# A change to a kernel

A Trainium2 kernel in raw Bass. Each change is traced through the code before it is run; then its result is given, and at the end why.

## The inputs

From the reference program:

~~~python
kernel_name = 'mk_conv_preact_d4_conv_nchw512_r2_b0df36'
~~~

The reference program's inputs, by name, type and shape:

~~~text
x: float32 [2, 256, 32, 32]
L0_conv_dw_w: float32 [256, 1, 3, 3]
L0_conv_dw_b: float32 [256]
L0_conv_ln_g: float32 [256]
L0_conv_ln_b: float32 [256]
L0_conv_off_w: float32 [256, 288]
L0_conv_off_b: float32 [288]
L0_conv_mask_w: float32 [256, 144]
L0_conv_mask_b: float32 [144]
L0_conv_in_w: float32 [256, 256]
L0_conv_in_b: float32 [256]
L0_conv_out_w: float32 [256, 256]
L0_conv_out_b: float32 [256]
L1_conv_w_pw1: float32 [512, 256]
L1_conv_w_pw2: float32 [256, 512]
L1_conv_star_scale: float32 [1]
L1_conv_star_bias: float32 [1]
L1_conv_rw_fc1_w: float32 [128, 256, 1, 1]
L1_conv_rw_fc1_b: float32 [128]
L1_conv_rw_conv_w: float32 [128, 128, 1, 1]
L1_conv_rw_conv_b: float32 [128]
L1_conv_rw_fc2_w: float32 [2048, 128, 1, 1]
L1_conv_rw_fc2_b: float32 [2048]
L1_conv_sp_fc1_w: float32 [128, 256, 3, 3]
L1_conv_sp_fc1_b: float32 [128]
L1_conv_sp_fc2_w: float32 [2048, 128, 3, 3]
L1_conv_sp_fc2_b: float32 [2048]
L1_conv_complex_weights: float32 [32, 17, 4, 2]
L1_conv_spatial_weights: float32 [32, 32, 4]
L2_conv_w_qkv: float32 [768, 256]
L2_conv_w_dw: float32 [768, 1, 5, 5]
L2_conv_w_pw: float32 [768, 8, 1, 1]
L2_conv_w_proj: float32 [256, 512]
L2_conv_bn_gamma: float32 [256]
L2_conv_bn_beta: float32 [256]
L2_conv_bn_mean: float32 [256]
L2_conv_bn_var: float32 [256]
L3_conv_dw_w: float32 [256, 1, 3, 3]
L3_conv_dw_b: float32 [256]
L3_conv_bn1_g: float32 [256]
L3_conv_bn1_b: float32 [256]
L3_conv_bn1_m: float32 [256]
L3_conv_bn1_v: float32 [256]
L3_conv_pw_w: float32 [256, 256, 1, 1]
L3_conv_pw_b: float32 [256]
L3_conv_bn2_g: float32 [256]
L3_conv_bn2_b: float32 [256]
L3_conv_bn2_m: float32 [256]
L3_conv_bn2_v: float32 [256]
~~~

## The kernel

This version passes the check below. Parts that the changes do not touch are left out, as marked.

~~~python
from contextlib import ExitStack
from itertools import groupby
import numpy as np
import concourse.bass as bass
from concourse import mybir
F32 = mybir.dt.float32
I32 = mybir.dt.int32
BF16 = mybir.dt.bfloat16
ALU = mybir.AluOpType
ACT = mybir.ActivationFunctionType
AX = mybir.AxisListType
B, C, H, W = 2, 256, 32, 32
PIX = H * W
P = 128
HALVES = C // P
COLS = B * PIX
# ... lines 17 to 21 left out
XX = W // 2
# ... lines 23 to 25 left out
XG = XX * GH
NPT = K2 * XG
ND = 5
MED, NF = 2 * C, 4
KM = MED // P
WT = 8
TILES = B * WT
# ... lines 33 to 72 left out
class Steps:
    def __init__(self, engine, sem):
        self.engine, self.sem, self.n = engine, sem, 0
    def add(self, ins):
        ins.then_inc(self.sem, 1)
        self.n += 1
        return self.n
# ... lines 80 to 82 left out
    def upto(self, n):
        self.engine.wait_ge(self.sem, n)
# ... lines 85 to 93 left out
def mixer_kernel(nc, x_in, out, w, xpad_dram, general_dram):
    cv_at, cv_n = channel_columns()
    with ExitStack() as ctx:
# ... lines 97 to 101 left out
        def words(at, n):
            assert at + n <= arena_words, (at, n)
            return arena[:, at:at + n]
# ... lines 105 to 108 left out
        X = take(HALVES * COLS).rearrange("p (h b q) -> p h b q", h=HALVES, b=B)
        Z = take(HALVES * B * HP * HP).rearrange("p (i y x) -> p i y x", y=HP, x=HP)
# ... lines 111 to 115 left out
        small = take(512)
# ... lines 117 to 120 left out
        Xi = X.rearrange("p h b (y x) -> p (h b) y x", y=H)
        def z_inner(i):
            return Z[:, i, PAD:PAD + H, PAD:PAD + W]
        st = small[:, 0:48].rearrange("p (i c s) -> p i c s", i=4, c=2)
        mv = small[:, 48:56].rearrange("p (i s) -> p i s", s=2)
        gq = small[:, 56:64].rearrange("p (s i) -> p s i", s=2)
        gm = small[:, 64:72].rearrange("p (s i) -> p s i", s=2)
        gvar, gsd, grs, gt, gnb = (small[:, 72 + 4 * j:76 + 4 * j] for j in range(5))
        amax, amax_all, within = (small[:, 92 + j:93 + j] for j in range(3))
        beyond = small[:, 95:96].bitcast(I32)
# ... lines 131 to 136 stand in the diff
        s_const, s_w0 = sem("consts_loaded"), sem("l0_weights_loaded")
        s_gn_stats, s_gn_means, s_gn_var = sem("gn_stats"), sem("gn_group_means"), sem("gn_var")
        s_gn_sd, s_gn_coef, s_z = sem("gn_sd"), sem("gn_coef"), sem("z_padded_written")
        s_zc = sem("z_unpadded_written")
        s_zb = sem("z_border_zero")
        s_x_new = sem("x_updated")
        s_dve, s_pool = sem("dve_steps"), sem("pool_steps")
        s_out = sem("output_stored")
# ... lines 145 to 153 stand in the diff
        Zc = words(o, HALVES * COLS).rearrange("p (i q) -> p i q", q=PIX)
        OM = words(o, XX * NOM).rearrange("p (x o) -> p x o", o=NOM); o += XX * NOM
        mask = words(o, 2 * NPT).rearrange("p (h k g) -> p h k g", h=2, k=K2); o += 2 * NPT
        mask_x = mask.rearrange("p h k (x g) -> p h k x g", g=GH)
        amax_part = small[:, 444:448]
        OMn = OM.rearrange("p x o -> p (x o)").rearrange("p (m x g) -> p m x g", x=XX, g=GH)
        wd_at = o
        o += ND * ND * XG
        hats1_y = words(o, 3 * NPT).rearrange("p (a k g) -> p a k g", a=3, k=K2); o += 3 * NPT
# ... lines 163 to 167 left out
        s_taps, s_dwt, s_act0 = sem("dw_tap_matrices"), sem("dw_by_tensor"), sem("last_image_padded_then_dw_sums_evacuated")
        s_dwp, s_dwa = sem("dw_tap_products"), sem("dw_tap_products_added")
        g1cm = words(r1, HALVES * COLS).rearrange("p (h x q) -> p h x q", h=HALVES, x=XX)
# ... lines 171 to 176 left out
        hats1_x = OM.rearrange("p x o -> p (x o)")[:, XX * NOM - 3 * NPT:].rearrange("p (a k g) -> p a k g", a=3, k=K2)
# ... lines 178 to 183 left out
        Wd1 = OM.rearrange("p x o -> p (x o)")[:, 0:ND * ND * XG].rearrange("p (i j g) -> p i j g", i=ND, j=ND)
        outT = words(r1, HALVES * COLS).rearrange("p (h x q) -> p h x q", h=HALVES, x=XX)
        s_xp, s_xpe = sem("xproj_ready"), sem("xproj_evacuated")
        s_shift = [sem(f"xproj_shifted_{j}") for j in range(4)]
# ... lines 188 to 197 left out
        s_wd = [sem(f"displacement_weights_{hf}") for hf in range(2)]
        s_pd, s_pp = sem("product_by_dve"), sem("product_by_pool")
        s_acc = sem("product_accumulated")
        s_outT, s_op, s_halo = sem("sampled_evacuated"), sem("out_projected"), sem("halo_columns")
# ... lines 202 to 214 left out
        pw2w = words(o, KM * C).rearrange("p (k c) -> p k c", k=KM); o += KM * C
# ... lines 216 to 223 left out
        V = [words(o + 4096 * b, 4096).rearrange("p (t c) -> p t c", t=WT) for b in range(B)]; o += 8192
# ... lines 225 to 228 left out
        U = [words(o + 4096 * b, 4096).rearrange("p (t c) -> p t c", t=WT) for b in range(B)]; o += 8192
# ... lines 230 to 233 left out
        racc = small[:, 322:326]
# ... lines 235 to 238 left out
        s_w1, s_w1b, s_craw = sem("l1_weights_loaded"), sem("l1_late_weights"), sem("l1_spectra_loaded")
# ... lines 240 to 244 left out
        s_uo = [sem(f"bounce_out_{b}") for b in range(B)]
# ... lines 246 to 277 left out
        vkm = words(o, 1024).rearrange("p (s b g m) -> p s b g m", s=2, b=B, g=2); o += 1024
        denw = words(o, 256).rearrange("p (s b g m) -> p s b g m", s=2, b=B, g=2); o += 256
# ... lines 280 to 282 left out
        padq = words(o, QKV_TILES * B * QROW * QROW).rearrange("p (t b y x) -> p t b y x", t=QKV_TILES, b=B, y=QROW); o += QKV_TILES * B * QROW * QROW
# ... lines 284 to 287 left out
        merged = flat[2].rearrange("p (s b g m) -> p s b g m", s=2, b=B, g=2)
        kacc = small[:, 370:386].rearrange("p (s g c) -> p s g c", s=2, g=2)
        ksum = small[:, 386:394].rearrange("p (s g b) -> p s g b", s=2, g=2)
        bnv, bnsd, bn_inv, bnt, bn_off = (small[:, 394 + 6 * j:400 + 6 * j] for j in range(5))
# ... lines 292 to 320 left out
        ATTEND = [(src, b, c, gr) for src in range(2) for b in range(B) for gr in range(2) for c in range(2)]
# ... lines 322 to 325 left out
        DVE_UNITS = [(t, b) for b in range(B) for t in DVE_TILES]
        pool_taps = [(t, a, b) for b in range(B) for a in range(TENSOR_TAPS[b][POOL_TILES[0]], K5) for t in POOL_TILES]
# ... lines 328 to 333 left out
        def tap_view(t, a, b):
            dy, dx = divmod(a, 5)
# ... lines 336 to 349 left out
        pk = small[:, 424:440].rearrange("p (a i) -> p a i", a=4)
        peaks = small[:, 444:446]
        dw3s = small[:, 480:498]
# ... lines 353 to 359 left out
        def tap3_view(i, tap):
            dy, dx = divmod(tap, 3)
# ... lines 362 to 372 left out
        for hf in range(HALVES):
            for j in ORDER:
                first = len(plan)
                shared = [n in POOL_PRODUCTS for n in range(first, first + ND)]
                turns = [sorted(range(ND), key=lambda p: shared[p]).index(p) for p in range(ND)]
                for i in turns if hf else range(ND):
# ... lines 379 to 382 left out
        dve_second = [(i, j) for j in ORDER for i in range(ND) if not by_pool[plan.index((1, j, i))]]
        second = {at: slot for slot, at in enumerate(dve_second)}
        def first_weight_at(slot):
            return divmod(slot + 16 if slot < PSUM_WEIGHTS else slot - PSUM_WEIGHTS, 4)
# ... lines 387 to 395 left out
        def shifted(hf, j, i):
            src = XSc[:, i:i + XX, hf * P:(hf + 1) * P] if j == 2 else XSd[:, j - (j > 2), i:i + XX, :]
            return src.rearrange("p x (g c) -> p x g c", c=CG)
        def product(eng, n):
            hf, j, i = plan[n]
            weight = weight_of(n).rearrange("p (x g) -> p x g", g=GH).unsqueeze(3).to_broadcast([P, XX, GH, CG])
            return eng.tensor_tensor(prods[n % NB].rearrange("p (x g c) -> p x g c", g=GH, c=CG),
                                     shifted(hf, j, i), weight, ALU.mult)
        def await_product_inputs(eng, n):
            hf, j, i = plan[n]
            if by_pool[n]:
                eng.wait_ge(s_wd[hf], 1)
            elif hf:
                eng.wait_ge(s_wd[1], second[i, j] // 4 + 2)
            elif n >= PSUM_WEIGHTS:
                eng.wait_ge(s_wd[0], n // 4 - 2)
            if j == 2:
                eng.wait_ge(s_halo, 32)
            else:
                eng.wait_ge(s_shift[j - (j > 2)], 64 * (hf + 1))
            if n >= NB:
                eng.wait_ge(s_acc, n - NB + 1)
        def tap_image(k, b, tap):
            dy, dx = divmod(tap, 3)
# ... lines 420 to 426 left out
        gen_dy, gen_dx = small[:, 440:441], small[:, 441:442]
# ... lines 428 to 449 left out
        def general_path(pool, g, any_beyond):
            with pool.If(any_beyond > 0):
                pool.wait_ge(s_mask, 1)
                pool.wait_ge(s_om, XX + 4)
# ... lines 454 to 456 left out
                blank = xpad_dram.rearrange("b y x c -> (b y x c)").rearrange("(n p q) -> n p q", p=P, q=XX * P)
# ... lines 458 to 460 left out
                for b in range(B):
                    for s_ in range(2):
                        rows = XSc[b * 64 + s_:(b + 1) * 64:2, PAD:PAD + XX, :]
                        g.dma_start(xpad_dram[b, REACH:REACH + H, REACH + XX * s_:REACH + XX * (s_ + 1), :], rows).then_inc(s_gen, 16)
# ... lines 465 to 469 left out
                for hf in range(HALVES):
# ... lines 471 to 478 left out
                    with pool.Fori(0, 2 * REACH) as i:
# ... lines 480 to 485 left out
                        with pool.Fori(0, 2 * REACH) as j:
# ... lines 487 to 492 left out
                            for b in range(B):
                                for s_ in range(2):
                                    src = xpad_dram[b, bass.ds(i, H), bass.ds(j + XX * s_, XX), hf * P:(hf + 1) * P]
# ... lines 496 to 498 left out
                            weight = gen_w[:, 0].rearrange("p (x g) -> p x g", g=GH).unsqueeze(3).to_broadcast([P, XX, GH, CG])
# ... lines 500 to 514 left out
        def _(sp):
            for i in range(4):
                h, b = divmod(i, 2)
                sp.dma_start(X[:, h, b, :], x_in[b, h * P:(h + 1) * P]).then_inc(s_x[i // 2], 16)
# ... lines 519 to 522 left out
            sp.dma_start(small[:, 96:103], w["small_consts"]).then_inc(s_const, 16)
# ... lines 524 to 529 left out
            sp.dma_start(outw, w["out_w"].rearrange("(k p) c -> p k c", p=P)).then_inc(s_w0, 16)
            sp.wait_ge(s_xpe, 8)
            sp.wait_ge(s_shz, 2)
            sp.dma_start(XSc[1::2, 0:PAD], XSc[0::2, XX:XX + PAD]).then_inc(s_halo, 16)
            sp.dma_start(XSc[0::2, PAD + XX:], XSc[1::2, PAD:2 * PAD]).then_inc(s_halo, 16)
            sp.wait_ge(s_halo, 32)
            for hf in range(HALVES):
                for a, j in enumerate(ORDER[1:]):
                    if hf:
                        sp.wait_ge(s_acc, ND * (a + 2))
                    d = 2 * (j - 2)
                    for b in range(B):
# ... lines 542 to 558 stand in the diff
                for t in range(WT):
                    sp.wait_ge(s_f1e, WT * b + t + 1)
                    sp.dma_start(w["bounce"][0, b, :, t, :], U[b][:, t, :]).then_inc(s_uo[b], 16)
            for b in range(B):
                sp.wait_ge(s_uo[b], 16 * WT)
                if b == 0:
                    sp.wait_ge(s_pw1, TILES)
                for t in range(WT):
                    rows = w["bounce"][0, b].rearrange("s w c -> (s w) c")[t * P:(t + 1) * P, :]
                    sp.dma_start(V[b][:, t, :], rows).then_inc(s_vi[WT * b + t], 16)
# ... lines 569 to 572 left out
            for b in range(B):
# ... lines 574 to 580 left out
            sp.wait_ge(s_x_new, 16)
# ... lines 582 to 586 left out
            sp.wait_ge(s_x_new, 24)
            sp.dma_start(pw3w, w["pw3_w"].rearrange("(k p) c -> p k c", p=P)).then_inc(s_w3, 16)
            for n, i in enumerate((0, 2, 1)):
                h, b = divmod(i, 2)
                sp.wait_ge(s_x_new, 24 + n + 1)
                sp.dma_start(out[b, h * P:(h + 1) * P], X[:, h, b, :]).then_inc(s_out, 16)
            for c in range(2):
                sp.wait_ge(s_x_new, 28 + c)
                sp.dma_start(out[1, P:2 * P, c * BANK:(c + 1) * BANK], X[:, 1, 1, c * BANK:(c + 1) * BANK]).then_inc(s_out, 16)
            sp.wait_ge(s_out, 80)
        @block.tensor
        def _(pe):
            def group_means(layer):
                pe.wait_ge(s_gn_stats, layer + 1)
                pe.matmul(psum[:, 7, 0:8], gmean, small[:, 56:64], start=True, stop=True).then_inc(s_gn_means, 1)
# ... lines 602 to 605 left out
            pe.wait_ge(s_act0, 1)
# ... lines 607 to 615 left out
            pe.wait_ge(s_zc, 4)
            pe.wait_ge(s_w0, 112)
            for n in range(8):
                if n < 4:
                    pe.wait_ge(s_act0, 2 if n < 2 else 3)
                else:
                    pe.wait_ge(s_xpe, n - 3)
                for u in range(2):
                    for k in range(HALVES):
                        lhs = Zc[:, 2 * k:2 * k + 2, :].rearrange("p b q -> p (b q)")[:, 2 * n + u::XX]
# ... lines 626 to 630 left out
            for t in TURN_ORDER:
                if t in XPROJ_BANKS:
                    pe.wait_ge(s_xpe, 5 + XPROJ_BANKS.index(t))
                for u in range(2):
                    for k in range(HALVES):
                        m = pe.transpose(psum[:, t, u * C + k * P:u * C + (k + 1) * P],
                                         x1cm[:, k, 2 * t + u::XX], ident)
                m.then_inc(s_x1t, 1)
            def turn_back(t):
                q, k = divmod(t, 2)
# ... lines 641 to 657 left out
            for t in range(2, XX):
# ... lines 659 to 666 left out
            pe.wait_ge(s_ome, XX)
# ... lines 668 to 675 left out
            for n in range(9):
                ky, kx = divmod(n, 3)
# ... lines 678 to 688 left out
                m.then_inc(s_wka, 1)
            pe.wait_ge(s_wd[0], 1)
            for n, (hf, j, i) in enumerate(plan):
                first, last = n % (ND * ND) == 0, n % (ND * ND) == ND * ND - 1
                if by_pool[n]:
                    pe.wait_ge(s_pp, upto_pool[n])
                else:
                    pe.wait_ge(s_pd, upto_dve[n])
                for xx in range(XX):
# ... lines 698 to 715 stand in the diff
            for c in range(CHUNKS):
                pe.wait_ge(s_fc1r, c + 1)
                pe.matmul(psum[:, 4 + c, :], convw, sr_act[:, c * BANK:(c + 1) * BANK], start=True, stop=True).then_inc(s_cv, 1)
            for i in range(TILES + 3):
                if i < TILES:
                    if i < 4:
                        pe.wait_ge(s_fc1r, i + 1)
                    else:
                        pe.wait_ge(s_pw1r, i - 3)
                    b, t = divmod(i, WT)
# ... lines 726 to 738 left out
            pe.wait_ge(s_w1b, 64)
# ... lines 740 to 746 left out
            for c in range(CHUNKS):
                b, yh = divmod(c, 2)
                for k in range(HALVES):
                    for tap in range(9):
                        dy, dx = divmod(tap, 3)
# ... lines 752 to 759 left out
            def spectrum(i):
                b, t = divmod(i, WT)
# ... lines 762 to 786 left out
            for n in range(KM * 4):
                km, r_ = divmod(n, 4)
                m = pe.transpose(psum[0:PARTS * NF, 4 + r_, km * P:(km + 1) * P], rparts[:, n].rearrange("p g f -> p (g f)"), ident)
            m.then_inc(s_rt, 1)
            def spatial_weight(i):
                b, t = divmod(i, WT)
# ... lines 793 to 797 left out
            for i in range(TILES + 1):
                if i < TILES:
                    b, t = divmod(i, WT)
# ... lines 801 to 826 left out
            for i in range(TILES + 1):
                if 2 <= i < TILES:
                    spatial_weight(i)
                if i >= 1:
                    n = i - 1
                    b, t = divmod(n, WT)
# ... lines 833 to 845 left out
                    if n % 4 == 3:
                        pe.wait_ge(s_o1e, n + 1)
                        pe.wait_ge(s_i2e, TILES)
                        for mh in range(HALVES):
                            j = n // 4 * 2 + mh
                            if j >= 4:
                                pe.wait_ge(s_x_new, 8 + j - 3)
                            for k in range(KM):
                                m = pe.matmul(psum[:, 4 + j % 4, :], pw2w[:, k, mh * P:(mh + 1) * P],
# ... lines 855 to 861 stand in the diff
                t, c = Q_ORDER[i // CHUNKS], i % CHUNKS
                if i >= 4:
                    pe.wait_ge(s_qp, i - 3)
                    pe.wait_ge(s_qf, i - 3)
                for k in range(HALVES):
                    m = pe.matmul(psum[:, i % 4, :], qkvw[:, k, t * P:(t + 1) * P], z2[:, k, c * BANK:(c + 1) * BANK],
                                  start=(k == 0), stop=(k == 1))
                m.then_inc(s_qkv, 1)
            def key_value_step(n):
# ... lines 871 to 889 left out
            def denominators(part):
                src, batches = (0, range(B)) if part == 0 else (1, [part - 1])
# ... lines 892 to 899 left out
            def merge_projection(m):
                src, b = divmod(m, 2)
# ... lines 902 to 924 left out
            def local_set(i):
# ... lines 926 to 935 left out
                dy, dx = divmod(tap, 5)
# ... lines 937 to 955 left out
            def project(i, ks):
                b, c, mh = i // 4, i // 2 % 2, i % 2
                if i in (2, 3):
                    pe.wait_ge(s_x_new, 16 + i - 1)
                for k in ks:
                    src, gr = divmod(k, 2)
                    m = pe.matmul(psum[:, proj_bank(i), :], merged[:, src, b, gr, mh * P:(mh + 1) * P],
# ... lines 963 to 1014 left out
            pe.wait_ge(s_x_new, 20)
# ... lines 1016 to 1034 left out
            for c in range(2):
                pe.wait_ge(s_att, 14 + 2 * c)
                for mh in range(HALVES):
                    project(4 + 2 * c + mh, (2, 3))
# ... lines 1039 to 1041 left out
            for n, i in enumerate(TENSOR_IMAGES3):
                pe.wait_ge(s_z, 8 + n)
                for tap in range(9):
                    dy, dx = divmod(tap, 3)
# ... lines 1046 to 1052 left out
            for b in range(B):
                pe.wait_ge(s_kept, 2 * (b + 1))
                for mh in range(HALVES):
                    for c in range(2):
                        for k in range(HALVES):
                            m = pe.matmul(psum[:, pw3_bank(b, mh) + c, :], pw3w[:, k, mh * P:(mh + 1) * P],
                                          h3[:, 2 * k + b, c * BANK:(c + 1) * BANK], start=(k == 0), stop=(k == 1))
                        if c == 1 or (b, mh) == (1, 1):
                            m.then_inc(s_pw3, 1)
        @block.vector
        def _(dve):
            v = nc.vector
            me = Steps(dve, s_dve)
            def moments(chunks):
                for i, c in chunks:
                    n = me.add(v.bn_stats(st[:, i, c, :], X.rearrange("p h b q -> p (h b) q")[:, i, c * BANK:(c + 1) * BANK]))
                return n
            ALL_CHUNKS = [(i, c) for i in range(4) for c in range(2)]
            def group_norm(layer, missing=ALL_CHUNKS):
# ... lines 1072 to 1078 stand in the diff
                v.tensor_copy(gq[:, 0, :], mv[:, :, 0]).then_inc(s_gn_stats, 1)
                if layer == 0:
                    dve.wait_ge(s_const, 80)
                    v.tensor_scalar(bnv, col("bn_v", 0, 6), GN_EPS, None, ALU.add).then_inc(s_bnv, 1)
                dve.wait_ge(s_gn_means, layer + 1)
                me.link(v.tensor_copy(small[:, 64:72], psum[:, 7, 0:8]))
                me.link(v.tensor_tensor(gt, gm[:, 0, :], gm[:, 0, :], ALU.mult))
                v.scalar_tensor_tensor(gvar, gm[:, 1, :], GN_EPS, gt, ALU.add, ALU.subtract).then_inc(s_gn_var, 1)
                dve.wait_ge(s_gn_sd, layer + 1)
                me.link(v.reciprocal(grs, gsd))
                newton(grs, gvar, gt)
# ... lines 1090 to 1096 stand in the diff
                    return
                if layer == 3:
                    for i in (0, 1):
                        v.tensor_scalar(z_inner(i), Xi[:, i], grs[:, i:i + 1], gnb[:, i:i + 1], ALU.mult, ALU.add).then_inc(s_zc, 1)
                    return
                for i in range(3 if layer == 0 else 4):
                    v.tensor_scalar(z_inner(i), Xi[:, i], grs[:, i:i + 1], gnb[:, i:i + 1], ALU.mult, ALU.add).then_inc(s_z, 1)
            def newton(r, var, t):
                me.link(v.tensor_tensor(t, r, r, ALU.mult))
                me.link(v.scalar_tensor_tensor(t, t, -0.5, var, ALU.mult, ALU.mult))
                me.link(v.scalar_tensor_tensor(r, t, 1.5, r, ALU.add, ALU.mult))
            for i in range(2):
                dve.wait_ge(s_x[i], 32)
                n = moments(ALL_CHUNKS[4 * i:4 * i + 4])
            me.upto(n)
            group_norm(0, [])
# ... lines 1113 to 1122 left out
            def evacuate_xproj(n):
                dve.wait_ge(s_xp, n + 1)
                v.tensor_tensor(XSc[:, PAD + 2 * n:PAD + 2 * n + 2, :], psum[:, XPROJ_BANKS[n % 4], :].rearrange("p (x c) -> p x c", c=C),
                                inb.unsqueeze(1).to_broadcast([P, 2, C]), ALU.add).then_inc(s_xpe, 1)
            for tap in range(9):
                if tap:
                    me.upto(tap_n)
# ... lines 1130 to 1133 left out
            dve.wait_ge(s_act0, 2)
            dve.wait_ge(s_w0, 112)
            evacuated = 0
            for tap in range(PE_TAPS[1, 1], 9):
                if tap > PE_TAPS[1, 1]:
                    me.upto(tap_n)
# ... lines 1140 to 1149 left out
            for turned_n, bank in enumerate(TURN_ORDER):
                dve.wait_ge(s_x1t, turned_n + 1)
                for t in (2 * bank, 2 * bank + 1):
                    n = me.add(v.bn_stats(ln_st[:, t, :], tiles[:, t, :]))
            me.upto(n)
            for t in range(XX):
                n = me.add(v.bn_aggr(ln_mv[:, t, :], ln_st[:, t, :]))
            me.upto(n)
# ... lines 1158 to 1162 left out
            for t in range(XX):
# ... lines 1164 to 1174 left out
            def highest_logits(hf, xs):
                at = slice(xs.start * GH, xs.stop * GH)
                me.link(v.tensor_reduce(sm_t[:, hf, at], logits[:, hf, :, xs].rearrange("p k x g -> p x g k"), AX.X, ALU.max))
# ... lines 1178 to 1192 left out
            me.upto(amax_n)
            me.link(v.tensor_reduce(amax, amax_part, AX.X, ALU.max))
            v.tensor_scalar(amax_all, amax, 1.0, None, ALU.is_le).then_inc(s_amax, 1)
            highest_logits(0, xs)
            dve.wait_ge(s_om, XX + 2)
# ... lines 1198 to 1200 left out
            def normalise_first_mask(n, lo, hi):
                dve.wait_ge(s_om, XX + 1 + 2 * n)
# ... lines 1203 to 1206 left out
            me.upto(early_n)
# ... lines 1208 to 1212 left out
            def weight_term(n):
                ky, kx = divmod(n, 3)
# ... lines 1215 to 1218 left out
            me.upto(masked_hat(0))
# ... lines 1220 to 1223 left out
            me.upto(hat_n)
# ... lines 1225 to 1228 left out
            dve.wait_ge(s_om, XX + 4)
            rec_n = me.add(v.reciprocal(sm_t[:, 1], psum[:, SUM_BANKS[2], 0:XG]))
            me.upto(hat_n)
            weight_term(6)
            weight_term(7)
            weight_term(8)
            me.upto(rec_n)
            v.scalar_tensor_tensor(mask[:, 1], mask[:, 1], within, sm_t[:, 1].unsqueeze(1).to_broadcast([P, K2, XG]),
                                   ALU.mult, ALU.mult).then_inc(s_mask, 1)
            v.tensor_scalar(dw3s[:, 0:9], col("dw3_w", 0, 9), bn_inv[:, 2:3], None, ALU.mult)
            dve.wait_ge(s_wka, 9)
            for n in range(len(plan)):
# ... lines 1241 to 1257 stand in the diff
                dve.wait_ge(s_pw1r, i + 1)
                v.tensor_tensor(xp[:, i, :], xp[:, i, :], xp[:, i, :], ALU.mult).then_inc(s_sq, 1)
                if i == 3:
                    dve.wait_ge(s_cvr, 4)
                    me.link(v.tensor_tensor(means[:, 0, 0:2], racc[:, 0:4:2], racc[:, 1:4:2], ALU.add))
                    v.tensor_scalar(means[:, 0, 0:2], means[:, 0, 0:2], 1.0 / PIX, None, ALU.mult).then_inc(s_rmean, 1)
            dve.wait_ge(s_cwe, 1)
            dve.wait_ge(s_w1b, 64)
            dve.wait_ge(s_pw1, TILES)
# ... lines 1267 to 1270 left out
            hidden = sr_act.rearrange("p (b y x) -> p b y x", b=B, y=H)
            span = [(0, 31), (0, 32), (1, 32)]
            for c in range(CHUNKS):
                b, yh = divmod(c, 2)
                rows = slice(16 * yh, 16 * yh + 16)
                dve.wait_ge(s_spr, c + 1)
                for dx, (lo, hi) in enumerate(span):
                    n = me.add(v.tensor_reduce(rsums[:, dx, b, rows], hidden[:, b, rows, lo:hi], AX.X, ALU.add))
            me.upto(n)
            for dy, (lo, hi) in enumerate(span):
                n = me.add(v.tensor_reduce(means[:, 1 + 3 * dy:4 + 3 * dy, 2:4], rsums[:, :, :, lo:hi], AX.X, ALU.add))
            me.upto(n)
# ... lines 1283 to 1288 left out
            me.link(v.tensor_reduce(lg_max, by_filter, AX.X, ALU.max))
            v.tensor_tensor(logits1, logits1, lg_max.unsqueeze(1).to_broadcast([P, NF, 16]), ALU.subtract).then_inc(s_rl, 1)
            dve.wait_ge(s_re, 1)
            me.link(v.tensor_reduce(lg_sum, by_filter, AX.X, ALU.add))
# ... lines 1293 to 1312 left out
            def update_x1(m):
                b, q = divmod(m, 2)
                for mh in range(HALVES):
                    j = 2 * m + mh
                    dve.wait_ge(s_p2, j + 1)
                    xv = X[:, mh, b].rearrange("p (j o) -> p o j", o=WT)[:, 4 * q:4 * q + 4, :]
                    v.tensor_tensor(xv, psum[:, 4 + j % 4, :].rearrange("p (o j) -> p o j", o=4), xv, ALU.add).then_inc(s_x_new, 1)
            for i in range(TILES):
# ... lines 1321 to 1324 left out
                if i == TILES - 2:
                    dve.wait_ge(s_x_new, 12)
                    moments([(0, 0), (0, 1), (2, 0), (2, 1)])
            update_x1(3)
            dve.wait_ge(s_x_new, 16)
            group_norm(2, [(1, 0), (1, 1), (3, 0), (3, 1)])
            def mask_products(n):
                src, b = divmod(n, 2)
# ... lines 1333 to 1348 left out
            def update_x2(i):
                b, c, mh = i // 4, i // 2 % 2, i % 2
# ... lines 1351 to 1354 left out
                xv = X[:, mh, b, c * BANK:(c + 1) * BANK]
                v.scalar_tensor_tensor(xv, psum[:, proj_bank(i), :], bn_inv[:, mh:mh + 1], xv, ALU.mult, ALU.add).then_inc(s_x_new, 1)
            def moments2(b, c):
                dve.wait_ge(s_x_new, 16 + 4 * b + 2 * c + 2)
                moments([(b, c), (2 + b, c)])
            done = 0
            for u, (t, b) in enumerate(DVE_UNITS):
                dve.wait_ge(s_qp, CHUNKS * Q_ORDER.index(t) + 2 * (b + 1))
                for tap in range(TENSOR_TAPS[b][t], K5):
                    if tap > TENSOR_TAPS[b][t]:
                        me.upto(tap_n)
# ... lines 1366 to 1392 left out
                                moments2(0, i // 2)
                    done += 1
            mask_products(3)
            invert_denominators(2)
            for n in (12, 14, 13, 15):
                weigh_queries(n)
            for i in range(4, 8):
                update_x2(i)
                if i == 5:
# ... lines 1402 to 1408 stand in the diff
                me.link(v.tensor_scalar(pk[:, 2 * a_ + 1, i:i + 1], pk[:, 2 * a_, i:i + 1], thresh, None, ALU.is_ge))
                return pk[:, 2 * a_ + 1, i:i + 1]
            def keep_hidden(i):
                if i in TENSOR_IMAGES3:
                    dve.wait_ge(s_h3, TENSOR_IMAGES3.index(i) + 1)
                else:
                    dve.wait_ge(s_dw3, i + 1)
                keep = keep_flags(0, i, h3[:, i, :], DW_THRESH)
                v.tensor_scalar(h3[:, i, :], h3[:, i, :], 0.0, keep, ALU.max, ALU.mult).then_inc(s_kept, 1)
            for tap in range(9):
                if tap:
                    me.upto(tap_n)
# ... lines 1421 to 1428 left out
            for tap in range(POOL_TAPS3, 9):
                if tap > POOL_TAPS3:
                    me.upto(tap_n)
# ... lines 1432 to 1438 left out
            for a_, i in enumerate((0, 2, 1)):
                dve.wait_ge(s_o3, a_ + 1)
                keep = keep_flags(1, i, o3[:, i, :], PW_THRESH)
                xv = X.rearrange("p h b q -> p (h b) q")[:, i, :]
                v.scalar_tensor_tensor(xv, o3[:, i, :], keep, xv, ALU.mult, ALU.add).then_inc(s_x_new, 1)
            for c in range(2):
                dve.wait_ge(s_o3, 4 + c)
                n = me.add(v.tensor_reduce(peaks[:, c:c + 1], o3[:, 3, c * BANK:(c + 1) * BANK], AX.X, ALU.max))
            me.upto(n)
            keep = pk[:, 3, 3:4]
            me.link(v.tensor_scalar(keep, peaks[:, 0:1], peaks[:, 1:2], PW_THRESH, ALU.max, ALU.is_ge))
            for c in range(2):
                xv = X[:, 1, 1, c * BANK:(c + 1) * BANK]
                v.scalar_tensor_tensor(xv, o3[:, 3, c * BANK:(c + 1) * BANK], keep, xv, ALU.mult, ALU.add).then_inc(s_x_new, 1)
        @block.scalar
        def _(act):
            a = nc.scalar
            warmed = [0]
            def load_table(function):
                a.activation(small[:, 448 + warmed[0]:449 + warmed[0]], hat_shift[:, 0:1], function)
                warmed[0] += 1
            def group_norm(layer, zc):
                load_table(ACT.Sqrt)
                act.wait_ge(s_gn_var, layer + 1)
                a.activation(gsd, gvar, ACT.Sqrt).then_inc(s_gn_sd, 1)
                if layer == 0:
                    act.wait_ge(s_bnv, 1)
                    a.activation(bnsd, bnv, ACT.Sqrt).then_inc(s_bnsd, 1)
                    for tap in range(4, 9):
                        ins = tap_matrix0(tap)
                    ins.then_inc(s_taps, 1)
# ... lines 1470 to 1481 stand in the diff
            for tap in range(4):
                tap_matrix0(tap)
            group_norm(0, Zc)
            a.activation(z_inner(3), Xi[:, 3], ACT.Identity, scale=grs[:, 3:4], bias=gnb[:, 3:4]).then_inc(s_act0, 1)
            act.wait_ge(s_z, 2)
            act.wait_ge(s_zb, 1)
            def tap_product(tap):
                if tap >= 5:
                    act.wait_ge(s_dwa, tap - 4)
                dst = (x1_chains[tap] if tap < 2 else dw_tmp[tap % 3]).rearrange("p (y x) -> p y x", y=H)
                if tap == 0:
                    ins = a.activation(dst, tap_image(0, 1, tap), ACT.Identity, scale=col("dw0_w", tap), bias=col("dw0_b", 0))
# ... lines 1494 to 1496 left out
            def evacuate_sums(k, b):
                act.wait_ge(s_dwt, 2 - b)
                for c, half, bank, to in QUARTERS3:
                    rows = slice(64 * half, 64 * half + 64)
                    if b == 1:
                        dst = psum[rows, DW_ACC[k, b] + c, :]
                    else:
                        dst = x1cm[rows, k, c * BANK:(c + 1) * BANK]
                    ins = a.activation(dst, psum[64 * to:64 * to + 64, PE_SUMS[k, b] + bank, :], ACT.Identity,
                                       bias=cv[rows, cv_at["dw0_b"][0] + k:cv_at["dw0_b"][0] + k + 1])
                ins.then_inc(s_act0, 1)
# ... lines 1508 to 1516 stand in the diff
            for tap in range(6, 9):
                tap_product(tap)
            load_table(ACT.Sqrt)
            act.wait_ge(s_lnv, 1)
            a.activation(ln_sd, ln_var, ACT.Sqrt).then_inc(s_lnsd, 1)
            load_table(ACT.Gelu)
            for t in range(8):
                q, k = divmod(t, 2)
                act.wait_ge(s_back, t + 1)
                a.activation(g1cm[:, k, 4 * q:4 * q + 4, :], psum[:, t, :].rearrange("p (x q) -> p x q", x=4), ACT.Gelu,
                             scale=col("ln_g", k), bias=col("ln_b", k)).then_inc(s_g1, 1)
# ... lines 1528 to 1539 left out
            def centre(dst, xs):
                at = dst[:, 1].rearrange("p k (x g) -> p k x g", g=GH)[:, :, xs]
                return a.activation(at, at, ACT.Identity, scale=-1.0, bias=hat_shift[:, 0:1])
            early, late, whole = slice(0, 8), slice(8, XX), slice(0, XX)
# ... lines 1544 to 1554 left out
            act.wait_ge(s_ome, XX)
# ... lines 1556 to 1572 left out
            a.activation(first_rest.rearrange("p d g -> p (d g)"), psum[:, 0:3, :].rearrange("p t q -> p (t q)")[:, 0:9 * XG], ACT.Copy).then_inc(s_wd[0], 1)
            act.wait_ge(s_wd[0], 1)
            for q in range(2):
                act.wait_ge(s_pd, 4 * (q + 1))
                a.activation(psum[:, 4 + q, :], first_rest[:, 4 * q:4 * q + 4, :].rearrange("p d g -> p (d g)"), ACT.Copy).then_inc(s_wd[0], 1)
            def copy_sampled(hf, q):
                a.activation(outT[:, hf, 4 * q:4 * q + 4, :], psum[:, 4 * hf + q, :].rearrange("p (x q) -> p x q", x=4),
                             ACT.Copy).then_inc(s_outT, 1)
            def second_weights(bank):
# ... lines 1582 to 1586 left out
                ins.then_inc(s_wd[1], 1)
            act.wait_ge(s_acc, ND * ND)
            act.wait_ge(s_wd[1], 1)
            copy_sampled(0, 0)
            copy_sampled(0, 1)
            act.wait_ge(s_outT, 1)
            second_weights(0)
            copy_sampled(0, 2)
            act.wait_ge(s_outT, 2)
            second_weights(1)
            copy_sampled(0, 3)
            act.wait_ge(s_outT, 3)
            second_weights(2)
            act.wait_ge(s_outT, 4)
            second_weights(3)
            act.wait_ge(s_acc, 2 * ND * ND)
            for q in range(4):
                copy_sampled(1, q)
            group_norm(1, Zc1)
            for c in range(CHUNKS):
                act.wait_ge(s_fc1, c + 1)
                a.activation(sr_act[:, c * BANK:(c + 1) * BANK], psum[:, c, :], ACT.Relu, bias=col("fc1_b")).then_inc(s_fc1r, 1)
            for c in range(CHUNKS):
                act.wait_ge(s_cv, c + 1)
                a.activation(sr_act[:, c * BANK:(c + 1) * BANK], psum[:, 4 + c, :], ACT.Relu, bias=col("conv_b"),
                             accum_out=racc[:, c:c + 1]).then_inc(s_cvr, 1)
            for i in range(TILES + 4):
# ... lines 1614 to 1616 left out
                if i >= 4:
                    n = i - 4
                    b, t = divmod(n, WT)
# ... lines 1620 to 1623 left out
            for c in range(CHUNKS):
# ... lines 1625 to 1627 left out
                a.activation(sr_act[:, c * BANK:(c + 1) * BANK], psum[:, c, :], ACT.Relu, bias=col("sp1_b")).then_inc(s_spr, 1)
# ... lines 1629 to 1647 left out
            for i in range(TILES + 1):
                if i >= 1:
                    n = i - 1
                    b, t = divmod(n, WT)
# ... lines 1652 to 1658 left out
            for n in range(TILES):
                b, t = divmod(n, WT)
# ... lines 1661 to 1664 left out
            group_norm(2, Zc2)
# ... lines 1666 to 1677 left out
            for i in range(QKV_TILES * CHUNKS):
                t, c = Q_ORDER[i // CHUNKS], i % CHUNKS
                b, yh = divmod(c, 2)
# ... lines 1681 to 1717 left out
            def add_offset(i):
                h = i // 2
                xv = X.rearrange("p h b q -> p (h b) q")[:, i]
                a.activation(xv, xv, ACT.Identity, bias=bn_off[:, h:h + 1]).then_inc(s_xoff, 1)
# ... lines 1722 to 1744 left out
            act.wait_ge(s_x_new, 24)
# ... lines 1746 to 1748 left out
            group_norm(3, None)
            def normalise3(i):
                a.activation(z_inner(i), Xi[:, i], ACT.Identity, scale=grs[:, i:i + 1], bias=gnb[:, i:i + 1]).then_inc(s_z, 1)
            def tap_product3(tap):
# ... lines 1753 to 1755 left out
                if tap == 0:
                    ins = a.activation(dst, tap3_view(1, tap), ACT.Identity, scale=dw3s[:, tap:tap + 1], bias=bn_off[:, 2:3])
                else:
                    ins = a.activation(dst, tap3_view(1, tap), ACT.Copy, scale=dw3s[:, tap:tap + 1])
                ins.then_inc(s_dwp, 1)
            def rectify(n):
                act.wait_ge(s_dwt, 3 + n)
                for c, half, bank, to in QUARTERS3:
                    rows = slice(64 * half, 64 * half + 64)
                    ins = a.activation(h3[rows, TENSOR_IMAGES3[n], c * BANK:(c + 1) * BANK], psum[64 * to:64 * to + 64, 2 * n + bank, :],
# ... lines 1766 to 1772 stand in the diff
            normalise3(3)
            for tap in range(2, POOL_TAPS3):
                tap_product3(tap)
            rectify(0)
            rectify(1)
            for n, i in enumerate((0, 2, 1)):
                h, b = divmod(i, 2)
                act.wait_ge(s_pw3, n + 1)
                bank = pw3_bank(b, h)
                a.activation(o3[:, i, :].rearrange("p (c q) -> p c q", c=2), psum[:, bank:bank + 2, :], ACT.Relu,
                             scale=bn_inv[:, 4 + h:5 + h], bias=bn_off[:, 4 + h:5 + h]).then_inc(s_o3, 1)
            for c in range(2):
                act.wait_ge(s_pw3, 4 + c)
                a.activation(o3[:, 3, c * BANK:(c + 1) * BANK], psum[:, pw3_bank(1, 1) + c, :], ACT.Relu,
                             scale=bn_inv[:, 5:6], bias=bn_off[:, 5:6]).then_inc(s_o3, 1)
        @block.gpsimd
        def _(pool):
# ... lines 1790 to 1798 left out
            g.memset(XSc[:, PAD + XX:], 0.0).then_inc(s_shz, 1)
# ... lines 1800 to 1802 left out
            for i in (1, 3):
                g.tensor_scalar(Zc[:, i], X.rearrange("p h b q -> p (h b) q")[:, i], grs[:, i:i + 1], gnb[:, i:i + 1],
                                ALU.mult, ALU.add).then_inc(s_zc, 1)
# ... lines 1806 to 1816 left out
            g.memset(small[:, 442:443], 0.0).then_inc(s_general, 1)
# ... lines 1818 to 1826 left out
            for ky, kx in TERM_ORDER:
# ... lines 1828 to 1834 left out
                for i, j in covered:
                    me.upto(me.n)
                    at = window[:, i[0]:i[1], j[0]:j[1], :]
                    ins = g.tensor_tensor(at, at, part(wk1, i, j), ALU.add)
                    if (ky, kx) == TERM_ORDER[-1]:
                        ins.then_inc(s_wd[1], 1)
                    else:
                        me.add(ins)
                if (ky, kx) != TERM_ORDER[-1]:
                    me.upto(me.n)
            for n in range(len(plan)):
                if by_pool[n]:
                    await_product_inputs(pool, n)
                    if n in last_of_half:
                        me.link(product(g, n))
                        add_general(pool, g, any_beyond, n)
                        g.memset(small[:, 443:444], 0.0).then_inc(s_pp, 1)
                    else:
                        product(g, n).then_inc(s_pp, 1)
            pool.wait_ge(s_acc, len(plan))
# ... lines 1855 to 1866 left out
            pool.wait_ge(s_x_new, 16)
# ... lines 1868 to 1909 left out
            pool.wait_ge(s_x_new, 24)
# ... lines 1911 to 1918 left out
def host_arrays(**i):
# ... lines 1920 to 1953 left out
    r["pw2_w"] = i["L1_conv_w_pw2"].T
    r["sp1_w"] = i["L1_conv_sp_fc1_w"].reshape(P, C, 9).transpose(1, 2, 0)
    r["fc2_w"] = np.concatenate([i["L1_conv_rw_fc2_w"][:, :, 0, 0].T[None], i["L1_conv_sp_fc2_w"].reshape(-1, P, 9).transpose(2, 1, 0)])
    bias = np.stack([i["L1_conv_rw_fc2_b"]] * 2 + [i["L1_conv_sp_fc2_b"]] * 2)
    r["fc2_b"] = bias.reshape(4, NF * KM, P).transpose(2, 1, 0).reshape(P, 64)
# ... lines 1959 to 2034 left out
def kernel(**inputs):
# ... lines 2036 to 2039 left out
    arrays = {"x_dram": np.ascontiguousarray(inputs.pop("x").reshape(B, C, PIX))}
    arrays.update({k + "_dram": a for k, a in host_arrays(**inputs).items()})
    aps = {k[:-5]: nc.dram_tensor(k, a.shape, mybir.dt.from_np(a.dtype), kind="ExternalInput").ap() for k, a in arrays.items()}
    out = nc.dram_tensor("out_dram", (B, C, PIX), F32, kind="ExternalOutput").ap()
    pad_image = nc.dram_tensor("xproj_padded", (B, PADDED, PADDED, C), F32).ap()
    general = nc.dram_tensor("general_sample", (HALVES, P, XX * P), F32).ap()
    aps["bounce"] = nc.dram_tensor("bounce", (2, B, P, WT, MED), F32).ap()
    mixer_kernel(nc, aps.pop("x"), out, aps, pad_image, general)
    r = run_bass_kernel_spmd(nc, [arrays], core_ids=[0])
    return r.results[0]["out_dram"].reshape(B, C, H, W)
~~~

## The check

Each version is built for the chip and then run in the instruction-level simulator with its race detector on. The run must end, and the outputs must be finite and agree with the reference within bounds. A version can fail by a data race, a semaphore race, a deadlock, NaN or inf, wrong values, a read of memory that it has not written, or a refusal by the build. The simulator fills memory that was never written with NaN and refuses most reads of bytes that still belong to an earlier tile.

## Change 1, to the kernel above

~~~diff
--- before.py
+++ after.py
@@ -131,6 +131,7 @@
         hat_shift = small[:, 96:99]
         part_mask = small[0:PARTS * NF, 99:101]
         ln_st = small[:, 104:200].rearrange("p (x s) -> p x s", s=6)
+        strip_st = small[:, 104:200].rearrange("p (i c s) -> p i c s", i=4, c=4)
         ln_mv = small[:, 200:232].rearrange("p (x s) -> p x s", s=2)
         ln_var, ln_sd, ln_rs, ln_t, ln_nb = (small[:, 232 + 16 * j:248 + 16 * j] for j in range(5))
         s_x = [sem(f"x_loaded_{j}") for j in range(2)]
@@ -145,9 +146,9 @@
         o = L
         inw = words(o, 512).rearrange("p (k c) -> p k c", k=2); o += 512
         omw = words(o, 2 * NOM).rearrange("p (k c) -> p k c", k=2); o += 2 * NOM
-        outw = words(o, 512).rearrange("p (k c) -> p k c", k=2); o += 512
         inb = words(o, C); o += C
         omb = words(o, NOM); o += NOM
+        outw = words(o, 512).rearrange("p (k c) -> p k c", k=2); o += 512
         XSc = words(o, (XX + 4) * C).rearrange("p (x c) -> p x c", c=C); o += (XX + 4) * C
         XSd = words(o, 4 * (XX + 4) * P).rearrange("p (d x c) -> p d x c", d=4, c=P); o += 4 * (XX + 4) * P
         r1 = o; o += 2 * HALVES * COLS
@@ -542,17 +543,22 @@
                         lo, hi = b * 64 + max(0, -d), b * 64 + 64 - max(0, d)
                         for lo, hi in ((lo, lo + 48), (lo + 48, hi)):
                             sp.dma_start(XSd[lo:hi, j - (j > 2)], XSc[lo + d:hi + d, :, hf * P:(hf + 1) * P]).then_inc(s_shift[j - (j > 2)], 16)
-            sp.wait_ge(s_x_new, 8)
+            sp.wait_ge(s_wd[1], 1)
+            sp.wait_ge(s_xpe, 8)
             for dst, name in ((fc1w, "fc1_w"), (pw1w, "pw1_w")):
                 sp.dma_start(dst, w[name].rearrange("(k p) c -> p k c", p=P)).then_inc(s_w1, 16)
             sp.dma_start(convw, w["conv_w"]).then_inc(s_w1, 16)
+            for j in range(4):
+                sp.wait_ge(s_shift[j], 128)
+            sp.wait_ge(s_acc, ND * ND + ND)
             sp.dma_start(dft, w["dft"]).then_inc(s_w1, 16)
+            sp.dma_start(pw2w, w["pw2_w"].rearrange("(k p) c -> p k c", p=P)).then_inc(s_w1b, 16)
+            sp.wait_ge(s_x_new, 8)
             sp.dma_start(craw, w["spectra"]).then_inc(s_craw, 16)
             sp.dma_start(ccoef, w["spectra_coef"]).then_inc(s_craw, 16)
             sp.dma_start(sp1w, w["sp1_w"].rearrange("(k p) t c -> p k t c", p=P)).then_inc(s_w1b, 16)
             sp.dma_start(spw, w["spatial_w"]).then_inc(s_w1b, 16)
             sp.dma_start(fc2b.rearrange("p f n -> p (f n)"), w["fc2_b"]).then_inc(s_w1b, 16)
-            sp.dma_start(pw2w, w["pw2_w"].rearrange("(k p) c -> p k c", p=P)).then_inc(s_w1b, 16)
             for c in range(3):
                 sp.dma_start(chunk_at[c], w["fc2_w"][c]).then_inc(s_str[c], 16)
             for b in range(B):
@@ -698,18 +704,19 @@
                     m = pe.matmul(psum[:, 4 * hf + xx // 4, xx % 4 * P:(xx % 4 + 1) * P], prods[n % NB][:, xx * P:(xx + 1) * P],
                                   ident, start=(first and xx % 4 == 0), stop=last, is_transpose=True, skip_group_check=True)
                 m.then_inc(s_acc, 1)
-            pe.wait_ge(s_outT, 8)
             for t in range(8):
                 mh, q = divmod(t, 4)
+                pe.wait_ge(s_outT, 5 + q)
                 for k in range(HALVES):
                     m = pe.matmul(psum[:, t, :], outw[:, k, mh * P:(mh + 1) * P],
                                   outT[:, k, 4 * q:4 * q + 4, :], start=(k == 0), stop=(k == 1))
                 m.then_inc(s_op, 1)
             group_means(1)
-            pe.wait_ge(s_zc, 8)
             pe.wait_ge(s_w1, 64)
             z2 = Zc1.rearrange("p (k b) q -> p k (b q)", k=2)
             for c in range(CHUNKS):
+                pe.wait_ge(s_zc, 5 + c // 2)
+                pe.wait_ge(s_act0, 4 + c // 2)
                 for k in range(HALVES):
                     m = pe.matmul(psum[:, c, :], fc1w[:, k], z2[:, k, c * BANK:(c + 1) * BANK], start=(k == 0), stop=(k == 1))
                 m.then_inc(s_fc1, 1)
@@ -855,7 +862,7 @@
                                               OT[b][:, k, t - 3:t + 1, :], start=(k == 0), stop=(k == KM - 1))
                             m.then_inc(s_p2, 1)
             group_means(2)
-            pe.wait_ge(s_zc, 12)
+            pe.wait_ge(s_zc, 10)
             pe.wait_ge(s_w2, 16)
             z2 = Zc2.rearrange("p (k b) q -> p k (b q)", k=2)
             for i in range(QKV_TILES * CHUNKS):
@@ -1072,7 +1079,7 @@
                 if missing:
                     me.upto(moments(missing))
                 for i in range(4):
-                    n = me.add(v.bn_aggr(mv[:, i, :], st[:, i, :, :]))
+                    n = me.add(v.bn_aggr(mv[:, i, :], (strip_st if layer == 1 else st)[:, i, :, :]))
                 me.upto(n)
                 me.link(v.tensor_tensor(gq[:, 1, :], mv[:, :, 0], mv[:, :, 0], ALU.mult))
                 me.link(v.tensor_tensor(gq[:, 1, :], gq[:, 1, :], mv[:, :, 1], ALU.add))
@@ -1090,7 +1097,7 @@
                 v.scalar_tensor_tensor(gnb, gm[:, 0, :], -1.0, grs, ALU.mult, ALU.mult).then_inc(s_gn_coef, 1)
                 dve.wait_ge(s_gn_coef, layer + 1)
                 if layer in (1, 2):
-                    for i in (0, 2):
+                    for i in ((0, 1), (0, 2))[layer - 1]:
                         v.tensor_scalar((Zc1, Zc2)[layer - 1][:, i], X.rearrange("p h b q -> p (h b) q")[:, i], grs[:, i:i + 1],
                                         gnb[:, i:i + 1], ALU.mult, ALU.add).then_inc(s_zc, 1)
                 if layer == 2:
@@ -1241,17 +1248,23 @@
                 if not by_pool[n]:
                     await_product_inputs(dve, n)
                     product(v, n).then_inc(s_pd, 1)
+            def strip_moments(t):
+                mh, q = divmod(t, 4)
+                dve.wait_ge(s_x_new, t + 1)
+                for b in range(B):
+                    strip = X[:, mh, b].rearrange("p (r x) -> p r x", x=XX)[:, :, 4 * q:4 * q + 4]
+                    n = me.add(v.bn_stats(strip_st[:, 2 * mh + b, q, :], strip))
+                return n
             for t in range(8):
                 mh, q = divmod(t, 4)
-                if t == 5:
-                    dve.wait_ge(s_x_new, 4)
-                    moments(ALL_CHUNKS[0:4])
                 dve.wait_ge(s_op, t + 1)
                 xv = X[:, mh].rearrange("p b (r x) -> p x (b r)", x=XX)[:, 4 * q:4 * q + 4, :]
                 v.scalar_tensor_tensor(xv, psum[:, t, :].rearrange("p (x r) -> p x r", x=4), col("out_b", mh), xv,
                                        ALU.add, ALU.add).then_inc(s_x_new, 1)
-            dve.wait_ge(s_x_new, 8)
-            group_norm(1, ALL_CHUNKS[4:8])
+                if t >= 1:
+                    strip_moments(t - 1)
+            me.upto(strip_moments(7))
+            group_norm(1, [])
             for i in range(TILES):
                 if i == 0:
                     me.link(v.memset(means, 0.0))
@@ -1402,7 +1415,7 @@
                     moments2(1, 0)
             dve.wait_ge(s_x_new, 24)
             group_norm(3, [(1, 1), (3, 1)])
-            dve.wait_ge(s_zc, 13)
+            dve.wait_ge(s_zc, 11)
             dve.wait_ge(s_zb, 3)
             def keep_flags(a_, i, data, thresh):
                 me.link(v.tensor_reduce(pk[:, 2 * a_, i:i + 1], data, AX.X, ALU.max))
@@ -1470,12 +1483,15 @@
                 act.wait_ge(s_gn_coef, layer + 1)
                 if zc is None:
                     return
-                if layer:
+                if layer == 1:
+                    for i in (2, 3):
+                        flatten(zc, i, s_act0)
+                if layer == 2:
                     for i in (1, 3):
-                        flatten(zc, i)
-            def flatten(zc, i):
+                        flatten(zc, i, s_zc)
+            def flatten(zc, i, sem_):
                 a.activation(zc[:, i], X.rearrange("p h b q -> p (h b) q")[:, i], ACT.Identity, scale=grs[:, i:i + 1],
-                             bias=gnb[:, i:i + 1]).then_inc(s_zc, 1)
+                             bias=gnb[:, i:i + 1]).then_inc(sem_, 1)
             def tap_matrix0(tap):
                 return a.activation(tap0[:, tap, :], ident, ACT.Copy, scale=col("dw0_w", 9 + tap))
             act.wait_ge(s_const, 80)
@@ -1508,9 +1524,9 @@
             for tap in range(3):
                 tap_product(tap)
             evacuate_sums(1, 1)
-            flatten(Zc, 0)
+            flatten(Zc, 0, s_zc)
             tap_product(3)
-            flatten(Zc, 2)
+            flatten(Zc, 2, s_zc)
             tap_product(4)
             tap_product(5)
             evacuate_sums(1, 0)
@@ -1766,7 +1782,7 @@
                                        ACT.Relu, scale=bn_inv[rows, 3:4], bias=bn_off[rows, 3:4])
                 ins.then_inc(s_h3, 1)
             normalise3(2)
-            act.wait_ge(s_zc, 14)
+            act.wait_ge(s_zc, 12)
             act.wait_ge(s_zb, 3)
             tap_product3(0)
             tap_product3(1)
~~~

### Trace

1. The diff, in order.
- `strip_st`: view of `small[:, 104:200]`, 4x4x6 words, the bytes of `ln_st`.
- `outw` is placed after `inb` and `omb`.
- SP: fc1w, pw1w and convw are gated by `s_wd[1]`>=1 and `s_xpe`>=8; dft and pw2w by `s_shift[j]`>=128 and `s_acc`>=30; the rest by `s_x_new`>=8.
- PE: `s_outT` 8 becomes 5+q; `s_zc` 8 becomes 5+c//2 plus `s_act0` 4+c//2; layer 2 waits for 10.
- DVE: layer 1 aggregates `strip_st`, flattens images 0 and 1, and takes statistics per strip; the layer 3 wait becomes 11.
- ACT: layer 1 flattens 2 and 3 on `s_act0`; layer 2 keeps `s_zc`; the last wait becomes 12.

2. `s_zc` count. Layer 0: ACT flattens 0 and 2, the pool does 1 and 3, total 4. Layer 1: DVE does two, total 6. Layer 2: DVE two and ACT two, total 10, which equals `pe.wait_ge(s_zc, 10)`. Layer 3: DVE images 0 and 1 give 11 and 12, matching `dve.wait_ge(s_zc, 11)` and `act.wait_ge(s_zc, 12)`. No printed wait keeps an old number; waits in omitted lines cannot be read.

3. `s_act0` count. `z_inner(3)` gives 1, `evacuate_sums(1, 1)` 2, `evacuate_sums(1, 0)` 3. Earlier waits are 1, 2 and 3. Layer 1 adds 4 for image 2 and 5 for image 3. All printed increments are by ACT, so a wait for 4 means image 2 and nothing else.

4. Does each fc1 chunk have its data? `z2 = Zc1.rearrange("p (k b) q -> p k (b q)")` makes image 2k+b. Chunk 0 (b=0) reads images 0 and 2: waits 5 and 4. Chunk 2 and chunk 3 read images 1 and 3: waits 6 and 5. DVE order is `(0, 1)`, so 5 is image 0. Could ACT's layer 2 increments stand in for 5 or 6? They follow `s_gn_coef`>=3, which follows layer 1's matmuls through `s_x_new` and `s_p2`. Later pw1 tiles read `z2` on the same PE after both waits have passed.

5. Are the X reads in layer 1 ordered? ACT reads images 2 and 3 after `s_gn_coef`>=2. DVE reached that increment after `strip_moments(7)` waited for `s_x_new`>=8, which covers every X write. The next X writes, `update_x1`, follow `s_p2`, downstream of fc1 on all four images. Ordered.

6. Out projection. Trip t=0 reads `outT[:, k, 0:4]` for k=0 and 1. ACT's `copy_sampled(0, q)` gives 1..4 and `copy_sampled(1, q)` gives 5..8, so 5+q names the exact piece. Trip 3 waits for 8; trips 4..7 ask for 5..8 again, already met.

7. PSUM during the overlap. At t=0 PE writes bank 0 while ACT may still read banks 5..7 in `copy_sampled(1, q)`. Banks differ. Bank 0 previously fed `copy_sampled(0, 0)` (value 1) and held the second weights, read by DVE products; PE waited on `s_pd` for every such product before its last accumulation. Bank 4 is written at t=4, after `s_outT`>=8. DVE then reads bank t, which ACT no longer touches.

8. Strip statistics. After update t, `strip_moments(t-1)` waits for `s_x_new`>=t. At t=1 it reads mh=0, q=0, strip columns 0:4, written by update 0. At t=5 it reads t=4: mh=1, q=0. Update t may still be in flight, yet it writes other columns or another half. Interleaved strips of successive updates already run unfenced in `xv`, with disjoint addresses. The last call waits for 8 and `me.upto` covers all the statistics.

9. Are the strips the right pixels, and are all slots written? `(r x)` with x=16 gives r=64; four columns give 256 elements, under the 512 used elsewhere. The update addresses the same `4q:4q+4`. The indices `2 * mh + b` and q fill all 16 slots, with equal counts, so the aggregate is the mean and variance of 1024 values. Image order 2h+b matches `(h b)`. The input is now a 3-D pattern `[P, 64, 4]`; whether `bn_stats` folds both free dimensions into one 6-word record is not stated by the Trainium skill. One start and several step/count pairs are an ordinary operand form, and VectorE reads SBUF. This stays a risk.

10. `strip_st` bytes. `ln_st` was last read by `bn_aggr` before `me.upto(n)`, long before. `ln_mv` starts at 200. `st` (0:48) is rewritten for layer 2 by chunks (0,*), (2,*) plus the four missing ones, so no layer 2 slot depends on layer 1.

11. Early weights. The new order from L, with NOM about 432 (XG=128 from 4 weights per bank), is inw 0..512, omw ..1376, inb ..1632, omb ..2064, outw ..2576, then XSc. fc1w, pw1w and convw need 256+1024+128=1408 words. Their addresses are omitted; if they start at L they end inside inb. Readers of inw and inb end by `s_xpe` 8. Those of omw and omb end before the masks, hence before the pool's last term raises `s_wd[1]` to 1. ACT's increments of `s_wd[1]` come later, as slot//4+2 shows. outw is beyond that range.

12. dft and pw2w. `s_acc`>=30 means 25 plus the five j=2 products of half 1, the last product readers of XSc; `s_shift` 128 = 2 halves x 4 DMAs x 16 finishes the DMA readers. The general path's XSc DMAs precede the pool's term loop. Would these writes hit outw, still unread? Lines 202-214 are omitted, so that address is not checkable. sp1w (2304 words) staying behind `s_x_new`>=8 fits a layout where it covers outw.

13. Can SP block? The shift DMAs were issued before the new waits. The j=2 products of half 1 need halo, weights and, through `s_acc`, the half 0 products, whose shift DMAs are already issued, so 30 is reached without a further DMA from SP. `s_w1` still totals 64 and `s_w1b` 64.

14. Weighing. All printed counts agree and no race follows from a printed line. The riskiest new access is the early weight DMA over retired layer 0 weights, closed by `sp.wait_ge(s_xpe, 8)` with `sp.wait_ge(s_wd[1], 1)`, and for XSc by `sp.wait_ge(s_shift[j], 128)` with `sp.wait_ge(s_acc, ND * ND + ND)`. What is left open is the unseen address of dft and pw2w against outw, and the 3-D statistics input. The forecast is a pass.

Verdict before the run: it passes the check (chance of passing: 75 in 100).

### Result

The version passed the check. It also gave the right result on a Trainium2 chip.

## Why change 1 passed

A near version deadlocked:

~~~text
DeadlockException: Deadlock detected!
simulate(): machine quiescent with 45 timeline(s) still parked — deadlock:
  core 0 I-250: parked on SemWait { wait: SyncWait { sync_type: semaphore, id: 112, ant_name: Some("x_updated"), wait_mode: sem_ge_imm, wait_value: Some(25), wait_reg: None }, receive_overhead_ns: 0 }
  core 0 I-3163: parked on SemWait { wait: SyncWait { sync_type: semaphore, id: 253, ant_name: Some("l3_pruned"), wait_mode: sem_ge_imm, wait_value: Some(2), wait_reg: None }, receive_overhead_ns: 29 }
[cut]
~~~

From that version to this one:

~~~diff
--- before.py
+++ after.py
@@ -1416,5 +1416,5 @@
             dve.wait_ge(s_x_new, 24)
             group_norm(3, [(1, 1), (3, 1)])
-            dve.wait_ge(s_zc, 13)
+            dve.wait_ge(s_zc, 11)
             dve.wait_ge(s_zb, 3)
             def keep_flags(a_, i, data, thresh):
~~~

The easiest place to break was the count on `s_zc`. Moving two of layer 1's `flatten` calls to `s_act0` removes two increments from every later total.

The printed increments are layer 0 four, layer 1 two from DVE (6), layer 2 two from DVE and two from ACT (10), and layer 3 two from DVE (12). The absolute waits must follow: `pe.wait_ge(s_zc, 10)`, `dve.wait_ge(s_zc, 11)`, `act.wait_ge(s_zc, 12)`.

The near version kept `dve.wait_ge(s_zc, 13)`, one above the final 12, so DVE could never pass it. DVE then never reaches `keep_hidden` or the X updates after it. That fits the message. I-250, parked on "x_updated" for 25, is likely SP's `sp.wait_ge(s_x_new, 24 + n + 1)` at n=0. I-3163, parked on "l3_pruned" for 2, is likely PE's `pe.wait_ge(s_kept, 2 * (b + 1))` at b=0. Both are downstream victims; the shown part of the message does not name the DVE wait itself.

With 11 the wait is met by the first layer 3 `s_zc` write, which DVE issues itself. The deciding rule comes from the code: a `wait_ge` must not exceed the increments that can arrive before it.

The trace in hindsight. The forecast was right. Step 2 decided it: it recounted `s_zc` as 4, 6, 10, 12 and matched the 10, 11 and 12 waits, which is exactly the line the near version had wrong. Steps 11 and 12 rested on left-out lines: the addresses of fc1w, pw1w, convw, dft and pw2w, the place of the general path's DMAs, and the readers of omw and omb. The pass settles those doubts for the simulated run, and that `bn_stats` takes the `[P, 64, 4]` strip; the separate chip run also gave the right result.

To carry over. When some increments of a cumulative semaphore move to another semaphore, recount the total layer by layer and check every later absolute wait, down to the last layer, against what can still arrive.
